# A change to a kernel

A Trainium2 kernel in raw Bass. Each change is traced through the code before it is run; then its result is given, and at the end why.

## The inputs

The reference program's inputs, by name, type and shape:

~~~text
x: float32 [100000, 64]
src: int32 [50000]
dst: int32 [50000]
edge_type_8: int32 [50000]
node_type_4: int32 [100000]
L0_gnn_k_lin: float32 [4, 64, 64]
L0_gnn_q_lin: float32 [4, 64, 64]
L0_gnn_v_lin: float32 [4, 64, 64]
L0_gnn_a_lin: float32 [4, 64, 64]
L0_gnn_rel_att: float32 [8, 64, 64]
L0_gnn_rel_msg: float32 [8, 64, 64]
L0_gnn_rel_pri: float32 [8]
L0_gnn_skip: float32 [4]
L1_gnn_proj_cosim: float32 [64, 64]
L1_gnn_W_ffn: float32 [64, 64]
L1_gnn_b_ffn: float32 [64]
L2_gnn_W0: float32 [64, 128]
L2_gnn_b0: float32 [128]
L2_gnn_W1: float32 [128, 64]
L2_gnn_b1: float32 [64]
L3_gnn_Wq: float32 [64, 64]
L3_gnn_bq: float32 [64]
L3_gnn_Wk: float32 [64, 64]
L3_gnn_bk: float32 [64]
L3_gnn_Wv: float32 [64, 64]
L3_gnn_bv: float32 [64]
L3_gnn_Wo: float32 [64, 64]
L3_gnn_bo: float32 [64]
L3_gnn_Wf: float32 [64, 64]
L3_gnn_bf: float32 [64]
L3_gnn_gamma: float32 [64]
L3_gnn_beta: float32 [64]
~~~

## The kernel

This version passes the check below. Parts that the changes do not touch are left out, as marked.

~~~python
from contextlib import ExitStack
import numpy as np
import concourse.bass as bass
from concourse import mybir
P = 128
D = 64
NODES = 100000
EDGES = 50000
GE = 512
TU = GE // P
U = 3
NG = -(-EDGES // (GE * U)) * U
EP = NG * GE
CH = EP // P
GN = 1024
RN = GN // P
NP = NG * GN
PADN = NODES
TW = 68
FAR = 8388608.0
BIG = 1.7e38
# ... lines 22 to 27 stand in the diff
ACT = mybir.ActivationFunctionType
AX = mybir.AxisListType.X
CONST_COLS = [("ident", 128), ("ones", 128), ("heads", 128), ("types", 4), ("rels", 4), ("less_rels", 4), ("eps", 1)]
# ... lines 31 to 46 left out
class Step:
    def __init__(self, n, k, s, u):
        self.n, self.k, self.s, self.u = n, k, s, u
# ... lines 50 to 53 left out
    def first(self):
# ... lines 55 to 58 left out
def wait(eng, sem, value, passed=None):
    if isinstance(value, int) and value <= 0:
        return
    eng.wait_ge(sem, value)
    if passed is not None and not isinstance(value, int):
        eng.sem_inc(passed, 1)
class Chain:
    def __init__(self, eng, sem, step, per):
        self.eng, self.sem, self.base, self.per, self.i = eng, sem, step.n * per, per, 0
# ... lines 68 to 72 left out
    def put(self, ins):
        self.i += 1
        assert self.i <= self.per
        ins.then_inc(self.sem, 1)
# ... lines 77 to 80 left out
class Norm:
    def __init__(self, sb, sem, name, rows):
        self.rows = rows
        self.sum = sb(f"{name}_sum", [P, rows], F32)
        self.cent = sb(f"{name}_cent", [P, rows, D], F32)
        self.sq = sb(f"{name}_sq", [P, rows, D], F32)
        self.ss = sb(f"{name}_ss", [P, rows], F32)
        self.std = sb(f"{name}_std", [P, rows], F32)
        self.rstd = sb(f"{name}_rstd", [P, rows], F32)
        self.centered = sem(f"{name}_centered")
        self.squared = sem(f"{name}_squared")
        self.summed = sem(f"{name}_summed")
        self.rooted = sem(f"{name}_rooted")
        self.chain = sem(f"{name}_chain")
    def over(self, small):
        return small[:, :].unsqueeze(2).broadcast_to([P, self.rows, D])
    def total(self, v, x):
        return v.tensor_reduce(self.sum[:, :], x, AX, ALU.add)
    def shift(self, v, x):
        v.scalar_tensor_tensor(out=self.cent[:, :, :], in0=self.over(self.sum), scalar=-1.0 / D, in1=x,
                               op0=ALU.mult, op1=ALU.add).then_inc(self.centered, 1)
# ... lines 102 to 104 left out
    def square(self, a, st):
        a.wait_ge(self.centered, st.n + 1)
        wait(a, self.summed, st.n)
        a.activation(self.sq[:, :, :], self.cent[:, :, :], ACT.Square).then_inc(self.squared, 1)
    def sum_squares(self, a, st):
        a.wait_ge(self.centered, st.n + 1)
# ... lines 111 to 126 left out
class Scope:
    def __init__(self, nc, ctx, tag):
        self.nc, self.ctx, self.tag, self.used = nc, ctx, tag, []
        ctx.callback(self.clear)
# ... lines 131 to 134 left out
    def sb(self, name, shape, dt=F32):
        return self.ctx.enter_context(self.nc.sbuf_tensor(f"{self.tag}_{name}", shape, dt))
    def ps(self, name, shape, dt=F32):
        return self.ctx.enter_context(self.nc.psum_tensor(f"{self.tag}_ps_{name}", shape, dt))
    def sem(self, name):
        self.used.append(self.nc.alloc_semaphore(f"{self.tag}_s_{name}"))
        return self.used[-1]
# ... lines 142 to 153 left out
def build(nc, x, node_type, src_idx, dst_idx, etype_row, dst_row, chunk_id, edge_id, consts, weights, out):
# ... lines 155 to 163 left out
    e.SD = dram("sd", [EP, D])
# ... lines 165 to 173 left out
    e.first_edge = dram("first_edge", [EP])
    with ExitStack() as ctx:
        keep = Scope(nc, ctx, "keep")
        e.pe_passed, e.sp_passed, e.pool_passed = [keep.sem(f"{n}_passed") for n in ("pe", "sp", "pool")]
        e.cst = keep.sb("consts", [P, CONST_W])
        e.wts = keep.sb("weights", [P, WEIGHT_W])
        e.C = {n: e.cst[:, a:b] for n, (a, b) in CONST_AT.items()}
# ... lines 181 to 187 left out
        e.gather0 = keep.sb("gather0", [P, NG, 2 * TU], I32)
# ... lines 189 to 195 left out
        e.idxsd = keep.sb("idxsd", [P, CH], I32)
        e.idx2 = keep.sb("idx2", [P, CH], I32)
# ... lines 198 to 209 stand in the diff
    UT = 9
    NB = -(-CH // P)
    with ExitStack() as ctx:
# ... lines 213 to 226 left out
        dstf = s.sb("dstf", [P, NG, TU])
        types = s.sb("types", [P, NG * RN], I32)
        row = [s.sb(f"row{i}", [P, RN, TW]) for i in range(UT)]
        xin = [s.sb(f"x{i}", [P, RN, D]) for i in range(UT)]
        pt = s.ps("pt", [P, P])
        pc = s.ps("pc", [P, 1])
        ps_major = [s.ps(f"major{i}", [P, CH]) for i in range(3)]
# ... lines 234 to 239 left out
        with nc.Block() as block:
# ... lines 241 to 271 left out
            def _(act):
# ... lines 273 to 280 left out
                for i in range(UT):
                    act.wait_ge(row_out[i], 16 * (NG // UT))
# ... lines 283 to 359 left out
class Dense:
    PARTS = 4
    def __init__(self, s, e, first, count, tight=False):
        self.s, self.e, self.first, self.count, self.tight = s, e, first, count, tight
        slots = lambda name: [s.sb(f"d{name}_{i}", [P, RN, D]) for i in range(U)]
        one = lambda name: s.sb(f"d{name}", [P, RN, D])
        self.xin, self.x2b, self.h2, self.x3, self.h3, self.x4 = [slots(n) for n in ("x", "x2b", "h2", "x3", "h3", "x4")]
        self.x2, self.hx, self.f1 = one("x2"), one("hx"), one("f1")
        self.h2t, self.h3t = s.sb("dh2t", [P, GE]), s.sb("dh3t", [P, GE])
        self.hid = s.sb("dhid", [P, 2, GE])
        self.ps_t2 = s.ps("dt2", [P, GE])
        self.ps_t3 = self.ps_t2 if tight else s.ps("dt3", [P, GE])
        self.ps_hid = [s.ps("dhid0", [P, GE])]
        self.ps_hid.append(self.ps_hid[0] if tight else s.ps("dhid1", [P, GE]))
        self.ps_m, self.ps_h = s.ps("dm", [P, RN, D]), s.ps("dh", [P, RN, 2, D])
        self.n2, self.n3, self.n4 = s.norm("dn2", RN), s.norm("dn3", RN), s.norm("dn4", RN)
        self.x_in, self.h2_out, self.h3_out, self.x4_out = [s.sems(n) for n in ("dxi", "dh2o", "dh3o", "dx4o")]
        (self.x2_done, self.x2b_done, self.h2_done, self.x3_done, self.h3_done, self.hx_done, self.x4_done, self.f1_done,
         self.g1_done) = [s.sem(n) for n in ("dx2", "dx2b", "dh2", "dx3", "dh3", "dhx", "dx4", "df1", "dg1")]
        self.t2, self.t2_kept, self.hid_ready, self.hid_kept, self.m_ready = [
            s.sem(n) for n in ("dt2", "dt2k", "dhidr", "dhidk", "dmr")]
        self.t3, self.t3_kept, self.h_ready = [s.sem(n) for n in ("dt3", "dt3k", "dhr")]
        self.rows = lambda b: b.unsqueeze(1).broadcast_to([P, RN, D])
# ... lines 383 to 386 left out
    def steps(self):
        return self.count + 4
    def sync(self, sp, st):
        if self.on(st):
            wait(sp, self.x2b_done, st.n - (U - 1), self.e.sp_passed)
            sp.dma_start(self.xin[st.s][:, :, :], node_rows(self.e.x, self.at(st))).then_inc(self.x_in[st.s], 16)
        b = st.back(2)
        if self.on(b):
            wait(sp, self.h2_done, b.n + 1, self.e.sp_passed)
            sp.dma_start(node_rows(self.e.U2, self.at(b) + EP), self.h2[b.s][:, :, :]).then_inc(self.h2_out[b.s], 16)
        b = st.back(4)
        if self.on(b):
            wait(sp, self.h3_done, b.n + 1, self.e.sp_passed)
            sp.dma_start(node_rows(self.e.U3, self.at(b) + EP), self.h3[b.s][:, :, :]).then_inc(self.h3_out[b.s], 16)
        b = st.back(6)
        if self.on(b):
            wait(sp, self.x4_done, b.n + 1, self.e.sp_passed)
            sp.dma_start(node_rows(self.e.out, self.at(b)), self.x4[b.s][:, :, :]).then_inc(self.x4_out[b.s], 16)
    def sync_end(self, sp):
        for sems in (self.h2_out, self.h3_out, self.x4_out):
            for i in range(U):
                wait(sp, sems[i], 16 * len(range(i, self.count, U)), self.e.sp_passed)
    def vector(self, v, st, part):
        e, d, f, g = self.e, st, st.back(2), st.back(4)
        n2, n3, n4 = self.n2, self.n3, self.n4
        if part == 0:
# ... lines 413 to 419 left out
            if self.on(f):
                v.wait_ge(self.x3_done, f.n + 1)
                n3.total(v, self.x3[f.s][:, :, :]).then_inc(n3.chain, 1)
            if self.on(d):
                v.wait_ge(self.x_in[d.s], 16 * (d.k + 1))
                v.tensor_tensor(self.x2[:, :, :], self.xin[d.s][:, :, :], self.rows(e.relu_b[:, :]), ALU.add).then_inc(self.x2_done, 1)
        if part == 1:
# ... lines 427 to 436 left out
            if self.on(d):
                v.wait_ge(self.x2_done, d.n + 1)
                n2.total(v, self.x2[:, :, :]).then_inc(n2.chain, 1)
# ... lines 440 to 442 left out
        if part == 2:
            if self.on(f):
                n3.sumsq(v, f)
            if self.on(d):
                wait(v, self.x3_done, d.n - (U - 1))
                v.tensor_tensor(self.x2b[d.s][:, :, :], self.x2[:, :, :], self.rows(e.W["b1_row"]), ALU.add).then_inc(self.x2b_done, 1)
# ... lines 449 to 468 left out
    def scalar(self, a, st, part):
        e, d, f, g, d1, f1 = self.e, st, st.back(2), st.back(4), st.back(1), st.back(3)
        eps = e.C["eps"]
        def scale_rows(n, h, b, out, done):
            a.wait_ge(n.chain, 2 * b.n + 2)
            wait(a, out[b.s], 16 * b.k)
            for j in range(RN):
                m = a.activation(h[b.s][:, j, :], n.cent[:, j, :], ACT.Relu, scale=n.rstd[:, j:j + 1])
            m.then_inc(done, 1)
        if part == 0:
            if self.on(g):
                a.wait_ge(self.h_ready, g.n + 1)
                wait(a, self.n4.summed, g.n)
                a.activation(self.n4.sq[:, :, :], self.ps_h[:, :, 0, :], ACT.Square).then_inc(self.n4.squared, 1)
                self.n4.root(a, g, eps)
        if part == 1:
            if self.on(f):
                self.n3.square(a, f)
            if self.on(d1):
                a.wait_ge(self.t2, d1.n + 1)
                a.copy(self.h2t[:, :], self.ps_t2[:, :]).then_inc(self.t2_kept, 1)
            if self.on(f1):
                a.wait_ge(self.t3, f1.n + 1)
                a.copy(self.h3t[:, :], self.ps_t3[:, :]).then_inc(self.t3_kept, 1)
        if part == 2:
            if self.on(f):
                self.n3.root(a, f, eps)
            if self.on(d1):
                for half in range(2):
                    a.wait_ge(self.hid_ready, 2 * d1.n + half + 1)
                    a.activation(self.hid[:, half, :], self.ps_hid[half][:, :], ACT.Relu, bias=e.W["b0"]).then_inc(self.hid_kept, 1)
            if self.on(d):
                self.n2.square(a, d)
        if part == 3:
            if self.on(f):
                scale_rows(self.n3, self.h3, f, self.h3_out, self.h3_done)
            if self.on(d):
                self.n2.root(a, d, eps)
                scale_rows(self.n2, self.h2, d, self.h2_out, self.h2_done)
    def tensor(self, pe, st, part):
        e, d, f = self.e, st.back(1), st.back(3)
        passed = e.pe_passed
        def turn(ps, rows):
            for c in range(4):
                m = pe.transpose(ps[:, c * P:(c + 1) * P], rows[:, 2 * c:2 * c + 2, :].rearrange("p a f -> p (a f)"),
                                 e.C["ident"])
            return m
        if part == 0:
            if self.on(d):
                wait(pe, self.h2_done, d.n + 1, passed)
                wait(pe, self.t2_kept, d.n, passed)
                if self.tight:
                    wait(pe, self.t3_kept, f.n, passed)
                turn(self.ps_t2, self.h2[d.s]).then_inc(self.t2, 1)
            if self.on(f):
                wait(pe, self.h3_done, f.n + 1, passed)
                wait(pe, self.t3_kept, f.n, passed)
                if self.tight:
                    wait(pe, self.t2_kept, min(d.n + 1, self.count), passed)
                turn(self.ps_t3, self.h3[f.s]).then_inc(self.t3, 1)
        if part == 1:
            if self.on(d):
                wait(pe, self.t2_kept, d.n + 1, passed)
                for half in range(2):
                    if self.tight:
                        wait(pe, self.hid_kept, 2 * d.n + half, passed)
                    else:
                        wait(pe, self.hid_kept, 2 * (d.n - 1) + half + 1, passed)
                    pe.matmul(self.ps_hid[half][:, :], e.W["w0"][64 * half:64 * half + 64, :],
                              self.h2t[64 * half:64 * half + 64, :], start=True, stop=True).then_inc(self.hid_ready, 1)
        if part == 2:
            if self.on(f):
                wait(pe, self.t3_kept, f.n + 1, passed)
                wait(pe, self.hx_done, f.n, passed)
                wait(pe, self.f1_done, f.n, passed)
                for bank in range(2):
                    pe.matmul(self.ps_h[:, 4 * bank:4 * bank + 4, :, :], e.C["ones"][0:1, :], self.e.bias_h[0:1, :, :, :],
# ... lines 546 to 550 left out
        if part == 3:
            if self.on(d):
# ... lines 553 to 556 left out
                    m = pe.matmul(self.ps_m[:, j, :], self.hid[:, a, c * P:(c + 1) * P], e.W["w1"],
                                  start=(j == 0), stop=(j == RN - 1), skip_group_check=True)
# ... lines 559 to 564 stand in the diff
        den = Dense(s, e, 0, count)
        ptr_out = s.sem("ptr_out")
        with nc.Block() as block:
            @block.gpsimd
            def _(pool):
                pairs = e.T0.rearrange("n (a b) -> (n a) b", b=2)
                for n in range(count):
                    wait(pool, den.x2_done, n, e.pool_passed)
                    for c in range(CH * n // count, CH * (n + 1) // count):
                        pool.indirect_dma_start(pairs, bass.IndirectOffsetOnAxis(ap=e.scat_ptr[:, c:c + 1], axis=0),
                                                e.ptr_pay[:, c, :], None, bounds_check=NP * TW // 2 - 1,
                                                oob_is_err=False).then_inc(ptr_out, 16)
                wait(pool, ptr_out, 16 * CH, e.pool_passed)
            @block.sync
            def _(sp):
                for n in range(count + 6):
                    den.sync(sp, den.step(n))
                den.sync_end(sp)
            @block.vector
            def _(v):
                for n in range(den.steps()):
                    for part in range(den.PARTS):
                        den.vector(v, den.step(n), part)
            @block.scalar
            def _(a):
                for n in range(den.steps()):
                    for part in range(den.PARTS):
                        den.scalar(a, den.step(n), part)
            @block.tensor
            def _(pe):
                for n in range(den.steps()):
                    for part in range(den.PARTS):
                        den.tensor(pe, den.step(n), part)
def scores(nc, e):
    with ExitStack() as ctx:
# ... lines 600 to 605 left out
        rest = s.sb("rest", [P, REST])
        rested = s.sem("rested")
# ... lines 608 to 612 left out
        prod = s.sb("prod", [D, GE])
        lmajor = s.sb("lmajor", [P, CH])
        lrows = s.sb("lrows", [P, NB, P])
        ps_t = s.ps("t", [P, 4, GE])
        ps_q, ps_kv, ps_r, ps_l = s.ps("q", [P, GE]), s.ps("kv", [P, GE]), s.ps("r", [D, GE]), s.ps("l", [P, TU])
        nrm = s.norm("n", R)
        gathered, et_in, h_out, xd_out, v_out = [s.sems(n) for n in ("g", "et", "ho", "xd", "vo")]
# ... lines 620 to 622 left out
        q_used, r_ready, kv_kept, prod_done, l_ready, l_kept = [s.sem(n) for n in ("qu", "rr", "kvk", "pd", "lr", "lk")]
        ptr_c = s.sem("ptr")
        with nc.Block() as block:
            @block.gpsimd
            def _(pool):
                def body(st):
# ... lines 629 to 633 left out
                    for u in range(R):
                        pool.indirect_dma_start(xg[i][:, u, :], None, e.T0,
                                                bass.IndirectOffsetOnAxis(ap=e.gather0[:, b.n, u:u + 1], axis=0),
                                                bounds_check=NP - 1, oob_is_err=False).then_inc(gathered[i], 16)
                        wait(pool, rested, b.n * R + u)
                        pool.memset(rest[:, :], 0.0).then_inc(rested, 1)
                run_groups(pool, body, U, 0)
            @block.sync
            def _(sp):
                def body(st):
                    if st.on():
                        wait(sp, q_used, st.n - (U - 1), e.sp_passed)
                        sp.dma_start(et[st.s][:, :], over_parts(e.etype_row, st.n * GE, P)).then_inc(et_in[st.s], 16)
                        wait(sp, gathered[st.s], 16 * R * (st.k + 1), e.sp_passed)
                        sp.dma_start(edge_rows(e.XD, st.n * GE, TW), xg[st.s][:, TU:R, :]).then_inc(xd_out[st.s], 16)
                    b = st.back(1)
                    if b.on():
                        wait(sp, h_done, b.n + 1, e.sp_passed)
                        sp.dma_start(edge_rows(e.U1, b.n * GE + EP), hid[b.s][:, 0:TU, :]).then_inc(h_out[b.s], 16)
# ... lines 653 to 662 left out
                for sems in (xd_out, h_out, v_out):
                    for i in range(U):
                        wait(sp, sems[i], 16 * (NG // U), e.sp_passed)
            @block.vector
            def _(v):
                def body(st):
# ... lines 669 to 673 left out
                    if st.on():
                        v.wait_ge(gathered[st.s], 16 * R * (st.k + 1))
# ... lines 676 to 785 left out
def softmax(nc, e):
    with ExitStack() as ctx:
# ... lines 788 to 796 left out
        ps_a, ps_b, ps_c = s.ps("a", [1, P]), s.ps("b", [1, P]), s.ps("c", [P, 1])
# ... lines 798 to 800 left out
        with nc.Block() as block:
# ... lines 802 to 827 left out
            def _(v):
# ... lines 829 to 833 left out
                def seg_scan(i, val, pre, x, is_max):
                    rev = slice(None, None, -1 if i % 2 else 1)
                    same = e.segn if i % 2 else e.segc
# ... lines 837 to 891 left out
def attend(nc, e):
    with ExitStack() as ctx:
# ... lines 894 to 897 left out
        same = [s.sb(f"same{i}", [D, GE]) for i in range(U)]
# ... lines 899 to 902 left out
        agg = [s.sb(f"agg{i}", [D, GE]) for i in range(U)]
# ... lines 904 to 909 left out
        ps_m, ps_y, ps_t = [s.ps(f"m{i}", [D, GE]) for i in range(U)], s.ps("y", [P, TU, 4, D]), s.ps("t", [P, GE])
        nrm = s.norm("n", TU)
        v_in, et_in, al_in, same_in, xd_in, h_out, xh_out = [s.sems(n) for n in ("v", "et", "al", "sa", "xd", "ho", "xho")]
        vx_low, vx_high, m_ready, am_done, agg_done, y_ready, y_sel, y2_done, y1_done, x1_done, h_done, turned, kept, oh_done, eq_off, eq_done = [
            s.sem(n) for n in ("vxl", "vxh", "mr", "am", "ag", "yr", "ys", "y2", "y1", "x1", "h", "tu", "kept", "oh", "eo", "ed")]
        with nc.Block() as block:
# ... lines 916 to 959 left out
            def _(v):
                def body(st):
# ... lines 962 to 990 left out
                    if b.on():
# ... lines 992 to 994 left out
                        wait(v, agg_done, b.n)
# ... lines 996 to 1003 left out
                    if b.on():
# ... lines 1005 to 1007 left out
                        v.tensor_tensor_scan(agg[i][:, :], same[i][:, :], am[:, :],
                                             0.0 if b.first() else agg[(i - 1) % U][:, GE - 1:GE],
                                             ALU.mult, ALU.add).then_inc(agg_done, 1)
                run_groups(v, body, U, 5)
            @block.scalar
            def _(a):
                def body(st):
                    g, t = st.back(5), st.back(6)
                    if t.on():
# ... lines 1017 to 1019 left out
                        a.copy(xh[t.s][:, :], ps_t[:, :]).then_inc(kept, 1)
# ... lines 1021 to 1027 left out
                    if st.on():
# ... lines 1029 to 1035 left out
                        a.activation(eq[i][:, :, :], eq[i][:, :, :], ACT.Relu, bias=e.C["ones"][:, 0:1], scale=-1.0).then_inc(eq_done, 1)
# ... lines 1037 to 1039 left out
                for sems in (h_out, xh_out):
                    for i in range(U):
                        a.wait_ge(sems[i], 16 * (NG // U))
            @block.tensor
            def _(pe):
                def body(st):
# ... lines 1046 to 1053 left out
                    if t.on():
                        wait(pe, h_done, t.n + 1, e.pe_passed)
                        wait(pe, kept, t.n, e.pe_passed)
                        for u in range(TU):
                            m = pe.transpose(ps_t[:, u * P:(u + 1) * P], hx[t.s][:, u, :], e.C["ident"])
                        m.then_inc(turned, 1)
                    if f.on():
                        wait(pe, agg_done, f.n + 1, e.pe_passed)
                        wait(pe, y_sel, f.n, e.pe_passed)
                        for u in range(TU):
                            m = pe.matmul(ps_y[:, u, :, :], agg[f.s][:, u * P:(u + 1) * P],
# ... lines 1065 to 1068 left out
def gather(pool, table, idx_all, gat, gathered, st, pos, rows, rest=None, rested=None):
    i = st.s
    for u in range(TU):
        c = pos * TU + u
        pool.indirect_dma_start(gat[i][:, u, :], None, table,
                                bass.IndirectOffsetOnAxis(ap=idx_all[:, c:c + 1], axis=0),
                                bounds_check=rows - 1, oob_is_err=False).then_inc(gathered[i], 16)
# ... lines 1076 to 1082 stand in the diff
        hd = [s.sb(f"hd{i}", [D, GE]) for i in range(U)]
        same = [s.sb(f"same{i}", [D, GE]) for i in range(U)]
        lastv = s.sb("lastv", [D, GE])
        hb = [s.sb(f"hb{i}", [D, GE]) for i in range(U)]
        prod = [s.sb(f"prod{i}", [D, GE]) for i in range(U)]
        diff = s.sb("diff", [D, GE])
# ... lines 1089 to 1091 left out
        sdr = [s.sb(f"sdr{i}", [P, TU, D]) for i in range(U)]
        nacc = s.sb("nacc", [P, 2, NG])
# ... lines 1094 to 1102 stand in the diff
        p_ready, relu_done, c_ready, c_kept, b_ready, b_kept, sq1, sq2 = [
            s.sem(n) for n in ("pr", "rd", "cr", "ck", "br", "bk", "sq1", "sq2")]
        cleared, fin, tot_done, n_ready, gate_done, rooted, clip_done = [
            s.sem(n) for n in ("clr", "fin", "td", "nr", "gd", "rt", "cl")]
        pos = lambda st: st.n * -1 + (NG - 1)
        with nc.Block() as block:
            @block.gpsimd
            def _(pool):
                def body(st):
                    wait(pool, turned, st.n - (U - 1), e.pool_passed)
                    wait(pool, sq1, st.n - (U - 1), e.pool_passed)
                    gather(pool, e.U1, e.idx1, hs, gathered, st, pos(st), 2 * EP)
                run_groups(pool, body, U, 0)
            @block.sync
            def _(sp):
                def body(st):
                    if st.on():
# ... lines 1120 to 1122 left out
                        sp.dma_start(same[i][:, :], over_parts(e.same_next, at, D)).then_inc(same_in[i], 16)
                    b = st.back(4)
# ... lines 1125 to 1131 stand in the diff
            def _(v):
                v.memset(nacc[D:P, :, :], 0.0).then_inc(cleared, 1)
                def body(st):
                    b = st.back(1)
# ... lines 1136 to 1142 stand in the diff
                        v.wait_ge(same_in[i], 16 * (st.k + 1))
                        v.scalar_tensor_tensor(out=lastv[:, :], in0=same[i][:, :], scalar=-1.0, in1=hd[i][:, :],
                                               op0=ALU.add, op1=ALU.mult).then_inc(last_done, 1)
                    if b.on():
                        v.wait_ge(diff_done, b.n + 1)
                        v.tensor_tensor_scan(sd[b.s][:, ::-1], same[b.s][:, ::-1], diff[:, ::-1],
                                             0.0 if b.first() else sd[(b.s - 1) % U][:, 0:1],
                                             ALU.mult, ALU.add).then_inc(sd_done, 1)
                    if st.on():
                        v.wait_ge(last_done, st.n + 1)
                        wait(v, sq2, st.n - (U - 1))
                        v.tensor_tensor_scan(hb[i][:, ::-1], same[i][:, ::-1], lastv[:, ::-1],
# ... lines 1155 to 1166 stand in the diff
                    ins.then_inc(fin, 1)
                    v.wait_ge(fin, n[0])
                v.wait_ge(sq1, NG)
                v.wait_ge(sq2, NG)
# ... lines 1171 to 1175 left out
                v.wait_ge(c_kept, NG)
# ... lines 1177 to 1181 left out
            def _(a):
                def body(st):
                    b = st.back(2)
                    if b.on():
                        a.wait_ge(p_ready, b.n + 1)
                        a.activation(act[:, :], ps_p[:, :], ACT.Relu).then_inc(relu_done, 1)
                    if st.on():
                        a.wait_ge(gathered[st.s], 16 * TU * (st.k + 1))
                        wait(a, sq1, st.n)
                        a.activation(junk_s[:, :, :], hs[st.s][:, :, :], ACT.Square,
                                     accum_out=nacc[:, 0, bass.ds(st.n, 1)]).then_inc(sq1, 1)
                    if b.on():
                        a.wait_ge(b_ready, b.n + 1)
                        wait(a, sd_out[b.s], 16 * b.k)
                        a.copy(sdr[b.s][:, :, :], ps_b[:, :, :]).then_inc(b_kept, 1)
                    if st.on():
                        a.wait_ge(hb_done, st.n + 1)
                        wait(a, sq2, st.n)
                        a.activation(junk_d[:, :], hb[st.s][:, :], ACT.Square,
                                     accum_out=nacc[0:D, 1, bass.ds(st.n, 1)]).then_inc(sq2, 1)
# ... lines 1202 to 1209 stand in the diff
                a.activation(e.gate[:, :], e.gate[:, :], ACT.Exp).then_inc(gate_done, 1)
            @block.tensor
            def _(pe):
                def body(st):
                    b = st.back(2)
                    if b.on():
                        wait(pe, prod_done, b.n + 1, e.pe_passed)
                        wait(pe, relu_done, b.n, e.pe_passed)
                        pe.matmul(ps_p[:, :], e.W["proj"][0:D, :], prod[b.s][:, :], start=True, stop=True).then_inc(p_ready, 1)
                        wait(pe, sd_done, b.n + 1, e.pe_passed)
                        wait(pe, b_kept, b.n, e.pe_passed)
                        for u in range(TU):
                            m = pe.transpose(ps_b[:, u, :], sd[b.s][:, u * P:(u + 1) * P], e.C["ident"][0:D, 0:D])
                        m.then_inc(b_ready, 1)
# ... lines 1224 to 1232 stand in the diff
                        wait(pe, c_kept, b.n, e.pe_passed)
                        for u in range(TU):
# ... lines 1235 to 1248 stand in the diff
        x1 = [s.sb(f"x1{i}", [D, GE]) for i in range(U)]
        agg = [s.sb(f"agg{i}", [D, GE]) for i in range(U)]
# ... lines 1251 to 1258 stand in the diff
            s.sem(n) for n in ("gm", "tu", "ag", "fr", "rd", "xd", "xr", "hd")]
        with nc.Block() as block:
            @block.gpsimd
# ... lines 1262 to 1268 stand in the diff
                def body(st):
                    b = st.back(1)
                    if b.on():
                        wait(sp, agg_done, b.n - (U - 1), e.sp_passed)
                        sp.dma_start(same[b.s][:, :], over_parts(e.same_prev, b.n * GE, D)).then_inc(same_in[b.s], 16)
# ... lines 1274 to 1277 left out
                    b = st.back(5)
# ... lines 1279 to 1285 stand in the diff
            def _(v):
                def body(st):
                    b, f, g = st.back(2), st.back(4), st.back(6)
# ... lines 1289 to 1307 stand in the diff
                        wait(v, x2_out[f.s], 16 * f.k)
                        wait(v, x_ready, f.n - (U - 1))
                        v.tensor_tensor(x2[f.s][:, :], ffn[f.s][:, :], x1[f.s][:, :], ALU.add).then_inc(x2_done, 1)
                    if g.on():
                        nrm.sumsq(v, g)
                    if st.on():
                        i = st.s
                        v.wait_ge(gathered[i], 16 * TU * (st.k + 1))
                        wait(v, turned, st.n - (U - 1))
                        v.tensor_tensor(gm[i][:, :, :], gat[i][:, :, :],
                                        e.gate[:, bass.ds(st.n * TU, TU)].unsqueeze(2).broadcast_to([P, TU, D]),
                                        ALU.mult).then_inc(gm_done, 1)
                    if g.on():
                        nrm.recip(v, c, g)
# ... lines 1322 to 1328 stand in the diff
                    b, g = st.back(3), st.back(6)
                    if g.on():
                        nrm.square(a, g)
                        nrm.root(a, g, e.C["eps"])
                    if b.on():
                        a.wait_ge(f_ready, b.n + 1)
                        wait(a, x2_done, b.n - (U - 1))
                        a.activation(ffn[b.s][:, :], ps_f[:, :], ACT.Relu, bias=e.W["bffn"][0:D, :]).then_inc(relu_done, 1)
# ... lines 1337 to 1343 stand in the diff
            def _(pe):
                def body(st):
                    d, f, x = st.back(1), st.back(3), st.back(5)
# ... lines 1347 to 1355 stand in the diff
                        wait(pe, relu_done, f.n, e.pe_passed)
# ... lines 1357 to 1367 stand in the diff
        rest = s.sb("rest", [P, REST])
        rested = s.sem("rested")
        gat = [s.sb(f"gat{i}", [P, TU, D]) for i in range(U)]
        own = [s.sb(f"own{i}", [P, TU, D]) for i in range(U)]
        same = [s.sb(f"same{i}", [D, GE]) for i in range(U)]
        x2 = [s.sb(f"x2{i}", [D, GE]) for i in range(U)]
        agg = [s.sb(f"agg{i}", [D, GE]) for i in range(U)]
# ... lines 1375 to 1379 left out
        ps_t = [s.ps(f"t{i}", [D, GE]) for i in range(U)]
        ps_o, ps_1, ps_2, ps_x, ps_h = (s.ps("o", [D, GE]), s.ps("h1", [P, GE]), s.ps("h2", [D, GE]),
                                        s.ps("x", [P, TU, D]), s.ps("h", [P, GE]))
        last = s.sb("last", [P, CH])
        nrm = s.norm("n", TU)
        gathered, own_in, same_in, x2_in, h_out, xh_out = [s.sems(n) for n in ("g", "own", "sa", "x2", "ho", "xo")]
        t_ready, o_ready, agg_done, hh_done, h1_ready, hid_done, h2_ready, x3_done = [
            s.sem(n) for n in ("tr", "or", "ag", "hh", "h1", "hid", "h2", "x3")]
        x_ready, x_kept, h_done, hx_turned, kept, last_done = [s.sem(n) for n in ("xr", "xk", "hd", "ht", "kp", "ld")]
        with nc.Block() as block:
# ... lines 1390 to 1396 left out
            def _(sp):
                def body(st):
                    if st.on():
# ... lines 1400 to 1402 left out
                        wait(sp, agg_done, st.n - (U - 1), e.sp_passed)
                        sp.dma_start(same[i][:, :], over_parts(e.same_prev, at, D)).then_inc(same_in[i], 16)
                    b = st.back(2)
                    if b.on():
                        wait(sp, x3_done, b.n - (U - 1), e.sp_passed)
                        sp.dma_start(x2[b.s][:, :], e.X2T[:, bass.ds(b.n * GE, GE)]).then_inc(x2_in[b.s], 16)
                run_groups(sp, body, U, 2)
            @block.vector
            def _(v):
                v.tensor_scalar(last[:, :], e.scat_ptr[:, :], FAR, None, ALU.is_lt).then_inc(last_done, 1)
                v.wait_ge(last_done, 1)
                def body(st):
# ... lines 1415 to 1432 left out
                    if b.on():
# ... lines 1434 to 1436 left out
                        v.tensor_tensor_scan(agg[i][:, :], same[i][:, :], ps_t[i][:, :],
                                             0.0 if b.first() else agg[(i - 1) % U][:, GE - 1:GE],
                                             ALU.mult, ALU.add).then_inc(agg_done, 1)
                    if g.on():
                        nrm.sumsq(v, g)
                    if b.on():
                        v.wait_ge(agg_done, b.n + 1)
                        v.wait_ge(o_ready, b.n + 1)
                        wait(v, h1_ready, b.n - (U - 1))
                        v.tensor_tensor(hh[i][:, :], ps_o[:, :], agg[i][:, :], ALU.add).then_inc(hh_done, 1)
# ... lines 1447 to 1453 left out
            def _(a):
# ... lines 1455 to 1475 left out
                for sems in (h_out, xh_out):
                    for i in range(U):
                        a.wait_ge(sems[i], 16 * (NG // U))
            @block.tensor
            def _(pe):
                def body(st):
# ... lines 1482 to 1492 left out
                    if st.on():
                        i = st.s
                        wait(pe, gathered[i], 16 * TU * (st.k + 1), e.pe_passed)
# ... lines 1496 to 1516 left out
def heads(nc, e):
    with ExitStack() as ctx:
        s = Scope(nc, ctx, "hd")
        gat = [s.sb(f"gat{i}", [P, TU, D]) for i in range(U)]
        xl = [s.sb(f"xl{i}", [P, GE]) for i in range(U)]
        same = [s.sb(f"same{i}", [P, GE]) for i in range(U)]
# ... lines 1523 to 1526 left out
        prod = s.sb("prod", [D, GE])
# ... lines 1528 to 1537 left out
        ps_t, ps_q, ps_k, ps_v, ps_s = s.ps("t", [D, GE]), s.ps("q", [D, GE]), s.ps("k", [D, GE]), s.ps("v", [D, GE]), s.ps("s", [P, GE])
        ps_h = [s.ps(f"h{i}", [P, TU, 2 * D]) for i in range(U)]
        nrm = s.norm("n", TU)
        gathered, xl_in, same_in, x4_out = [s.sems(n) for n in ("g", "xl", "sa", "xo")]
# ... lines 1542 to 1718 left out
    put = lambda name, a: c.__setitem__((slice(0, a.shape[0]), slice(*CONST_AT[name])), a)
# ... lines 1720 to 1730 left out
    def put(name, a, row=0, col=0):
        a = np.asarray(a)
        at = WEIGHT_AT[name][0] + col
        w[row:row + a.shape[0], at:at + a.shape[1]] = a
# ... lines 1735 to 1805 left out
~~~

## The check

Each version is built for the chip and then run in the instruction-level simulator with its race detector on. The run must end, and the outputs must be finite and agree with the reference within bounds. A version can fail by a data race, a semaphore race, a deadlock, NaN or inf, wrong values, a read of memory that it has not written, or a refusal by the build. The simulator fills memory that was never written with NaN and refuses most reads of bytes that still belong to an earlier tile.

## Change 1, to the kernel above

~~~diff
--- before.py
+++ after.py
@@ -22,6 +22,8 @@
 EPS = 1e-5
 LAST = 2
 REST = 128
+IN_DF = 22
+IN_PR = 23
 F32 = mybir.dt.float32
 I32 = mybir.dt.int32
 ALU = mybir.AluOpType
@@ -198,12 +200,12 @@
         e.segc = keep.sb("segc", [P, CH])
         e.segn = keep.sb("segn", [P, CH])
         tables(nc, e, dst_row, chunk_id, edge_id, src_idx, dst_idx, node_type, consts, weights)
-        dense(nc, e, NG)
+        dense(nc, e, NG - IN_DF - IN_PR)
         scores(nc, e)
         softmax(nc, e)
         attend(nc, e)
-        difference(nc, e)
-        propagate(nc, e)
+        difference(nc, e, NG - IN_DF - IN_PR, IN_DF)
+        propagate(nc, e, NG - IN_PR, IN_PR)
         mlp(nc, e)
         heads(nc, e)
 def tables(nc, e, dst_row, chunk_id, edge_id, src_idx, dst_idx, node_type, consts, weights):
@@ -559,6 +561,23 @@
                 m.then_inc(self.m_ready, 1)
     def step(self, n):
         return Step(n, n // U, n % U, U)
+class Hosted:
+    def __init__(self, den):
+        self.den = den
+    def beside(self, emit, n):
+        step, part = n // Dense.PARTS, n % Dense.PARTS
+        if step < self.den.steps():
+            emit(self.den.step(step), part)
+    def rest(self, emit, n):
+        for n in range(n, self.den.steps() * Dense.PARTS):
+            self.beside(emit, n)
+    def sync(self, sp, n):
+        if n % Dense.PARTS == 0 and n // Dense.PARTS < self.den.count + 6:
+            self.den.sync(sp, self.den.step(n // Dense.PARTS))
+    def sync_rest(self, sp, n):
+        for n in range(n, (self.den.count + 6) * Dense.PARTS):
+            self.sync(sp, n)
+        self.den.sync_end(sp)
 def dense(nc, e, count):
     with ExitStack() as ctx:
         s = Scope(nc, ctx, "den")
@@ -1076,7 +1095,7 @@
         if rest is not None:
             wait(pool, rested, st.n * TU + u)
             pool.memset(rest[:, :], 0.0).then_inc(rested, 1)
-def difference(nc, e):
+def difference(nc, e, first, count):
     with ExitStack() as ctx:
         s = Scope(nc, ctx, "df")
         hs = [s.sb(f"hs{i}", [P, TU, D]) for i in range(U)]
@@ -1094,9 +1113,11 @@
         ntot = s.sb("ntot", [P, 2])
         nsq = s.sb("nsq", [P, 2])
         scale = s.sb("scale", [P, 1])
-        ps_t = [s.ps(f"t{i}", [D, GE]) for i in range(U)]
-        ps_p, ps_c, ps_b = s.ps("p", [D, GE]), s.ps("c", [P, TU]), s.ps("b", [P, TU, D])
-        ps_n = s.ps("n", [P, 2])
+        ps_t, ps_p, ps_bcn = s.ps("t", [D, GE]), s.ps("p", [D, GE]), s.ps("bcn", [P, GE])
+        ps_b = ps_bcn[:, 0:TU * D].rearrange("p (u f) -> p u f", f=D)
+        ps_c, ps_n = ps_bcn[:, TU * D:TU * D + TU], ps_bcn[:, TU * D + TU:TU * D + TU + 2]
+        hosted = Hosted(Dense(s, e, first, count, tight=True))
+        den = hosted.den
         gathered, hd_in, same_in, sd_out = [s.sems(n) for n in ("g", "hd", "sa", "so")]
         turned, last_done, hb_done, prod_done, diff_done, sd_done = [
             s.sem(n) for n in ("tu", "ld", "hb", "pd", "dd", "sdd")]
@@ -1125,7 +1146,9 @@
                     if b.on():
                         wait(sp, b_kept, b.n + 1, e.sp_passed)
                         sp.dma_start(edge_rows(e.SD, pos(b) * GE), sdr[b.s][:, :, :]).then_inc(sd_out[b.s], 16)
+                    hosted.sync(sp, st.n)
                 run_groups(sp, body, U, 4)
+                hosted.sync_rest(sp, NG + 4)
                 for i in range(U):
                     wait(sp, sd_out[i], 16 * (NG // U), e.sp_passed)
             @block.vector
@@ -1136,7 +1159,7 @@
                     if b.on():
                         v.wait_ge(turned, b.n + 1)
                         wait(v, b_ready, b.n - (U - 1))
-                        v.tensor_tensor(diff[:, :], ps_t[b.s][:, :], hb[b.s][:, :], ALU.subtract).then_inc(diff_done, 1)
+                        v.tensor_tensor(diff[:, :], ps_t[:, :], hb[b.s][:, :], ALU.subtract).then_inc(diff_done, 1)
                     if st.on():
                         i = st.s
                         v.wait_ge(hd_in[i], 16 * (st.k + 1))
@@ -1155,12 +1178,14 @@
                                              0.0 if st.first() else hb[(i - 1) % U][:, 0:1],
                                              ALU.mult, ALU.subtract).then_inc(hb_done, 1)
                     if b.on():
-                        v.tensor_tensor(prod[b.s][:, :], ps_t[b.s][:, :], hb[b.s][:, :], ALU.mult).then_inc(prod_done, 1)
+                        v.tensor_tensor(prod[b.s][:, :], ps_t[:, :], hb[b.s][:, :], ALU.mult).then_inc(prod_done, 1)
                     if st.on():
                         v.wait_ge(hb_done, st.n + 1)
                     if b.on():
                         v.wait_ge(sd_done, b.n + 1)
+                    hosted.beside(lambda step, part: den.vector(v, step, part), st.n)
                 run_groups(v, body, U, 1)
+                hosted.rest(lambda step, part: den.vector(v, step, part), NG + 1)
                 n = [0]
                 def link(ins):
                     n[0] += 1
@@ -1202,8 +1227,10 @@
                     if b.on():
                         a.wait_ge(c_ready, b.n + 1)
                         a.copy(e.gate[:, bass.ds(pos(b) * TU, TU)], ps_c[:, :]).then_inc(c_kept, 1)
+                    hosted.beside(lambda step, part: den.scalar(a, step, part), st.n)
                 a.wait_ge(cleared, 1)
                 run_groups(a, body)
+                hosted.rest(lambda step, part: den.scalar(a, step, part), NG + LAST)
                 a.wait_ge(n_ready, 1)
                 a.activation(nsq[:, :], ps_n[:, :], ACT.Sqrt).then_inc(rooted, 1)
                 a.wait_ge(clip_done, 1)
@@ -1224,9 +1251,9 @@
                     if st.on():
                         i = st.s
                         wait(pe, gathered[i], 16 * TU * (st.k + 1), e.pe_passed)
-                        wait(pe, prod_done, st.n - (U - 1), e.pe_passed)
+                        wait(pe, prod_done, st.n, e.pe_passed)
                         for u in range(TU):
-                            m = pe.transpose(ps_t[i][:, u * P:(u + 1) * P], hs[i][:, u, :], e.C["ident"])
+                            m = pe.transpose(ps_t[:, u * P:(u + 1) * P], hs[i][:, u, :], e.C["ident"])
                         m.then_inc(turned, 1)
                     if b.on():
                         wait(pe, relu_done, b.n + 1, e.pe_passed)
@@ -1235,14 +1262,14 @@
                             m = pe.matmul(ps_c[:, u:u + 1], act[:, u * P:(u + 1) * P], e.C["ones"][0:D, 0:1],
                                           start=(u == 0), stop=(u == TU - 1), skip_group_check=True)
                         m.then_inc(c_ready, 1)
+                    hosted.beside(lambda step, part: den.tensor(pe, step, part), st.n)
                 run_groups(pe, body)
+                hosted.rest(lambda step, part: den.tensor(pe, step, part), NG + LAST)
                 wait(pe, tot_done, 1, e.pe_passed)
                 pe.matmul(ps_n[:, :], e.C["ones"], ntot[:, :], start=True, stop=True).then_inc(n_ready, 1)
-def propagate(nc, e):
+def propagate(nc, e, first, count):
     with ExitStack() as ctx:
         s = Scope(nc, ctx, "pr")
-        rest = s.sb("rest", [P, REST])
-        rested = s.sem("rested")
         gat = [s.sb(f"gat{i}", [P, TU, D]) for i in range(U)]
         gm = [s.sb(f"gm{i}", [P, TU, D]) for i in range(U)]
         same = [s.sb(f"same{i}", [D, GE]) for i in range(U)]
@@ -1251,8 +1278,9 @@
         ffn = [s.sb(f"ffn{i}", [D, GE]) for i in range(U)]
         x2 = [s.sb(f"x2{i}", [D, GE]) for i in range(U)]
         h2 = [s.sb(f"h2{i}", [P, TU, D]) for i in range(U)]
-        ps_t, ps_x = [s.ps(f"t{i}", [D, GE]) for i in range(U)], [s.ps(f"x{i}", [P, TU, D]) for i in range(U)]
-        ps_f = s.ps("f", [D, GE])
+        ps_t, ps_f, ps_x = s.ps("t", [D, GE]), s.ps("f", [D, GE]), s.ps("x", [P, 2, TU, D])
+        hosted = Hosted(Dense(s, e, first, count, tight=True))
+        den = hosted.den
         nrm = s.norm("n", TU)
         gathered, same_in, x1_in, x2_out, h2_out = [s.sems(n) for n in ("g", "sa", "x1", "x2", "h2")]
         gm_done, turned, agg_done, f_ready, relu_done, x2_done, x_ready, h_done = [
@@ -1262,7 +1290,7 @@
             def _(pool):
                 def body(st):
                     wait(pool, gm_done, st.n - (U - 1), e.pool_passed)
-                    gather(pool, e.SD, e.idxsd, gat, gathered, st, st.n, EP, rest, rested)
+                    gather(pool, e.SD, e.idxsd, gat, gathered, st, st.n, EP)
                 run_groups(pool, body, U, 0)
             @block.sync
             def _(sp):
@@ -1279,7 +1307,9 @@
                     if b.on():
                         wait(sp, x2_done, b.n + 1, e.sp_passed)
                         sp.dma_start(e.X2T[:, bass.ds(b.n * GE, GE)], x2[b.s][:, :]).then_inc(x2_out[b.s], 16)
+                    hosted.sync(sp, st.n)
                 run_groups(sp, body, U, 5)
+                hosted.sync_rest(sp, NG + 5)
                 for i in range(U):
                     wait(sp, x2_out[i], 16 * (NG // U), e.sp_passed)
             @block.vector
@@ -1289,19 +1319,19 @@
                     c = Chain(v, nrm.chain, g, 2)
                     if g.on():
                         v.wait_ge(x_ready, g.n + 1)
-                        c.put(nrm.total(v, ps_x[g.s][:, :, :]))
+                        c.put(nrm.total(v, ps_x[:, g.n % 2, :, :]))
                     if b.on():
                         i = b.s
                         v.wait_ge(turned, b.n + 1)
                         v.wait_ge(same_in[i], 16 * (b.k + 1))
                         wait(v, agg_done, b.n)
                         wait(v, f_ready, b.n - (U - 1))
-                        v.tensor_tensor_scan(agg[i][:, :], same[i][:, :], ps_t[i][:, :],
+                        v.tensor_tensor_scan(agg[i][:, :], same[i][:, :], ps_t[:, :],
                                              0.0 if b.first() else agg[(i - 1) % U][:, GE - 1:GE],
                                              ALU.mult, ALU.add).then_inc(agg_done, 1)
                     if g.on():
                         c.join()
-                        nrm.shift(v, ps_x[g.s][:, :, :])
+                        nrm.shift(v, ps_x[:, g.n % 2, :, :])
                     if f.on():
                         v.wait_ge(relu_done, f.n + 1)
                         v.wait_ge(x1_in[f.s], 16 * (f.k + 1))
@@ -1322,7 +1352,9 @@
                         wait(v, h2_out[g.s], 16 * g.k)
                         nrm.relu_to(v, h2[g.s][:, :, :]).then_inc(h_done, 1)
                         c.end()
+                    hosted.beside(lambda step, part: den.vector(v, step, part), st.n)
                 run_groups(v, body, U, 6)
+                hosted.rest(lambda step, part: den.vector(v, step, part), NG + 6)
             @block.scalar
             def _(a):
                 def body(st):
@@ -1337,7 +1369,9 @@
                     if g.on():
                         a.wait_ge(h_done, g.n + 1)
                         a.dma_start(edge_rows(e.U2, g.n * GE), h2[g.s][:, :, :]).then_inc(h2_out[g.s], 16)
+                    hosted.beside(lambda step, part: den.scalar(a, step, part), st.n)
                 run_groups(a, body, U, 6)
+                hosted.rest(lambda step, part: den.scalar(a, step, part), NG + 6)
                 for i in range(U):
                     a.wait_ge(h2_out[i], 16 * (NG // U))
             @block.tensor
@@ -1347,9 +1381,9 @@
                     if d.on():
                         i = d.s
                         wait(pe, gm_done, d.n + 1, e.pe_passed)
-                        wait(pe, agg_done, d.n - (U - 1), e.pe_passed)
+                        wait(pe, agg_done, d.n, e.pe_passed)
                         for u in range(TU):
-                            m = pe.transpose(ps_t[i][:, u * P:(u + 1) * P], gm[i][:, u, :], e.C["ident"])
+                            m = pe.transpose(ps_t[:, u * P:(u + 1) * P], gm[i][:, u, :], e.C["ident"])
                         m.then_inc(turned, 1)
                     if f.on():
                         wait(pe, agg_done, f.n + 1, e.pe_passed)
@@ -1357,11 +1391,13 @@
                         pe.matmul(ps_f[:, :], e.W["ffnT"][0:D, :], agg[f.s][:, :], start=True, stop=True).then_inc(f_ready, 1)
                     if x.on():
                         wait(pe, x2_done, x.n + 1, e.pe_passed)
-                        wait(pe, nrm.centered, x.n - (U - 1), e.pe_passed)
+                        wait(pe, nrm.centered, x.n - 1, e.pe_passed)
                         for u in range(TU):
-                            m = pe.transpose(ps_x[x.s][:, u, :], x2[x.s][:, u * P:(u + 1) * P], e.C["ident"][0:D, 0:D])
+                            m = pe.transpose(ps_x[:, x.n % 2, u, :], x2[x.s][:, u * P:(u + 1) * P], e.C["ident"][0:D, 0:D])
                         m.then_inc(x_ready, 1)
+                    hosted.beside(lambda step, part: den.tensor(pe, step, part), st.n)
                 run_groups(pe, body, U, 5)
+                hosted.rest(lambda step, part: den.tensor(pe, step, part), NG + 5)
 def mlp(nc, e):
     with ExitStack() as ctx:
         s = Scope(nc, ctx, "ml")
~~~

### Trace

1. Hunks in order.
- Constants: `IN_DF = 22`, `IN_PR = 23`.
- Calls: `dense` takes 99-45 = 54 groups, `difference` gets (54, 22), `propagate` gets (76, 23).
- `Hosted`: emits one part of a Dense step per outer body.
- `difference` PSUM: `ps_t` goes from three tensors to one; `ps_b`, `ps_c`, `ps_n` become slices of `ps_bcn`; a tight `Dense` is added.
- `difference` queues: `beside` or `sync` closes each body and `rest` follows; `prod_done` is now awaited at `st.n`.
- `propagate`: `rest` and `rested` are removed; there is one `ps_t`, `ps_x` is [P,2,TU,D], and a tight `Dense` is added; `agg_done` is awaited at `d.n`, `centered` at `x.n - 1`; the four queues get hosted parts.

2. Coverage. NG = ceil(50000/1536)*3 = 99. Ranges 0..53, 54..75 and 76..98 cover every node group once. The mapping `self.at(st)` is left out; `first` is stored for it. The U2 rows are written in `dense`, `difference` and `propagate`, all before `mlp`. Nothing is missing here.

3. PSUM space. `ps_t` [64,512] fp32 is 2 KiB, one bank; `ps_p` one; `ps_bcn` one. Tight Dense: `ps_t2` one (shared with t3), `ps_hid[0]` one (shared), `ps_m` 8*64*4 = 2 KiB one, `ps_h` 4 KiB two. That makes 3 + 5 = 8 banks. In `propagate`, `ps_x` is 2*4*64*4 = 2048 bytes, one bank, so again 8. It fits. The SBUF total cannot be formed from the printed lines.

4. Removed `rest`: `gather` tests `if rest is not None` before it waits on `rested`, so no orphan wait is left.

5. Single `ps_t` in `difference`. PE body n waits `prod_done >= n`, so prod of group n-1 has been computed; the subtraction of the same group sits earlier on the Vector queue, before the prod instruction. Vector body n makes prod n-1 after `turned >= n`, from PE body n-1. Vector body n asks nothing of PE body n, so this wait by itself closes no cycle.

6. Shared bank `ps_bcn`. PE transposes into `ps_b` and raises `b_ready`, then waits `relu_done >= b.n+1` and `c_kept >= b.n` before the matmul into `ps_c`. The Scalar copy of `ps_b` starts after `b_ready` and raises `b_kept`, which PE does not await before `ps_c`. For b.n = 0 the Scalar read of columns 0..255 and the PE write of columns 256..259 can overlap in one bank. The Trainium skill's PSUM page calls a same bank and quadrant access by two engines a collision even at different addresses. This is a possible conflict from body 2 onward, dependent on timing.

7. `ps_x` in `propagate`: `centered >= x.n-1` leaves group x.n-1 perhaps still being read in its half while PE writes the other half of the same bank. This has the same character as step 6; by address the halves are disjoint.

8. Does the hosted order close a cycle? The Vector, Scalar and PE queues run body(n), then piece n, which is part n%4 of step n//4. For PE and Scalar in `difference`, Scalar body n opens with `a.wait_ge(p_ready, b.n + 1)`, b = n-2, hence p_ready >= n-1. PE raises it to n-1 in PE body n, after PE piece n-1. Therefore any PE piece m that waits for Scalar piece m+1 is stuck.

9. PE part 1, tight. The code is `wait(pe, self.hid_kept, 2 * d.n + half, passed)` with d = back(1). First trip with d on: step 1, d.n = 0, part 1, so piece 5. It waits `t2_kept >= 1`; Scalar part 1 of step 1 supplies that in Scalar piece 5, with d1 = back(1) = 0. Scalar body 5 wants p_ready >= 4, which PE body 5 already raised, since it precedes PE piece 5. So `h2t` is filled. Half 0 waits for 0, which returns at once, and the matmul raises `hid_ready` to 1. Half 1 waits `hid_kept >= 1`.

10. Who raises `hid_kept` to 1? Only Scalar part 2: `a.activation(self.hid[:, half, :], ...).then_inc(self.hid_kept, 1)` with d1.n = 0 in step 1, that is Scalar piece 6. It follows Scalar body 6. Body 6 has b.n = 4 and waits p_ready >= 5. PE has run bodies 0..5, with b.n = 0..3, so p_ready = 4. The fifth increment is in PE body 6, behind the half 1 wait in PE piece 5. PE waits for Scalar piece 6, Scalar waits for PE body 6: a closed cycle with no timing in it.

11. Could Scalar overtake? The Trainium skill gives ScalarE strict FIFO, and a queued wait holds what follows. PE may pull only weight loads ahead; matmuls stay in program order, so the `p_ready` matmul of body 6 cannot pass. The `beside` call is the last line of both bodies, so placement does not help. The body of `run_groups` is left out; `n // Dense.PARTS` and the comparison with `steps()` need an ordinary integer, and the trace takes it as that.

12. Is this already present in `dense`? There `tight` is False: half 1 waits `2*(d.n-1)+half+1`, which is 0 for d.n = 0, and no outer body stands between parts. There Scalar goes straight from part 1 to part 2. The tight waits run for the first time in this version.

13. A second instance: PE part 0 of step 3 (piece 12), f.n = 0, waits `t2_kept >= min(2+1, 22) = 3`, supplied by Scalar piece 13, after Scalar body 13, which wants p_ready >= 12 from PE body 13. It is the same cycle, reached only if the first were absent. `propagate` repeats the pattern once its groups flow: Scalar body m waits `f_ready >= m-2`, raised in PE body m. At m = 6, with PE in piece 5, it needs f_ready >= 4 while PE body 5 has brought it to 3.

14. Weighing. The hang at PE piece 5 of `difference` is certain on every schedule. The bank overlap in step 6 starts a few bodies earlier but is only possible, and its operands are disjoint by address. A build refusal would rest on unseen parts. The forecast is that execution stops in `difference`, PE waiting on `hid_kept` and Scalar on `p_ready`, with the shared banks as the second risk.

Verdict before the run: it deadlocks (chance of passing: 5 in 100).

### Result

The version failed with a data race.

~~~text
PsumBankConflict: PSUM bank conflict (core 0): PE WRITE(df_ps_bcn) and the earlier Activation READ(df_ps_bcn) both use PSUM bank 2, partitions 0-31, and nothing orders them: the earlier instruction is Activation instruction #2902 and engine PE is only synchronized with Activation instructions through #2900.
Prior Instruction I-36054 : ACT TensorCopy wait:S[df_s_br]>=1 out=[dt.float32@df_sdr0_set:[[256, 128], [1, 256]]] in=[dt.float32@df_ps_bcn_set:[[512, 128], [1, 256]]]  update:S[df_s_bk]++1
Current Instruction I-38288 :  PE Matmult wait:S[df_s_rd]>=1 out=[dt.float32@df_ps_bcn_set+256:[[512, 128], [1, 1]]] in=[dt.float32@keep_consts_set+128:[[397, 64], [1, 1]], dt.float32@df_act_set:[[512, 64], [1, 128]]] start_tensor_calc=True stop_tensor_calc=False tile_size=(64, 128) tile_position=(0, 0) 
~~~

## Trying a fix

Step 6 found it: I-36054, the Activation copy `df_sdr0` from `df_ps_bcn`, against PE I-38288 writing column 256 of bank 2 before `b_kept`. The reverse order and step 7's `ps_x` need bank waits too, and `ps_n` gets one as well; steps 10 and 13 still close cycles, so tight Dense pieces must move.

~~~diff
--- before.py
+++ after.py
@@ -523,4 +523,5 @@
                     wait(pe, self.t3_kept, f.n, passed)
                 turn(self.ps_t2, self.h2[d.s]).then_inc(self.t2, 1)
+        if part == (1 if self.tight else 0):
             if self.on(f):
                 wait(pe, self.h3_done, f.n + 1, passed)
@@ -529,8 +530,8 @@
                     wait(pe, self.t2_kept, min(d.n + 1, self.count), passed)
                 turn(self.ps_t3, self.h3[f.s]).then_inc(self.t3, 1)
-        if part == 1:
+        if part in (1, 2):
             if self.on(d):
                 wait(pe, self.t2_kept, d.n + 1, passed)
-                for half in range(2):
+                for half in ((part - 1,) if self.tight else range(2 * (2 - part))):
                     if self.tight:
                         wait(pe, self.hid_kept, 2 * d.n + half, passed)
@@ -1246,4 +1247,5 @@
                         wait(pe, sd_done, b.n + 1, e.pe_passed)
                         wait(pe, b_kept, b.n, e.pe_passed)
+                        wait(pe, c_kept, b.n, e.pe_passed)
                         for u in range(TU):
                             m = pe.transpose(ps_b[:, u, :], sd[b.s][:, u * P:(u + 1) * P], e.C["ident"][0:D, 0:D])
@@ -1258,5 +1260,5 @@
                     if b.on():
                         wait(pe, relu_done, b.n + 1, e.pe_passed)
-                        wait(pe, c_kept, b.n, e.pe_passed)
+                        wait(pe, b_kept, b.n + 1, e.pe_passed)
                         for u in range(TU):
                             m = pe.matmul(ps_c[:, u:u + 1], act[:, u * P:(u + 1) * P], e.C["ones"][0:D, 0:1],
@@ -1266,4 +1268,5 @@
                 run_groups(pe, body)
                 hosted.rest(lambda step, part: den.tensor(pe, step, part), NG + LAST)
+                wait(pe, c_kept, NG, e.pe_passed)
                 wait(pe, tot_done, 1, e.pe_passed)
                 pe.matmul(ps_n[:, :], e.C["ones"], ntot[:, :], start=True, stop=True).then_inc(n_ready, 1)
@@ -1392,5 +1395,5 @@
                     if x.on():
                         wait(pe, x2_done, x.n + 1, e.pe_passed)
-                        wait(pe, nrm.centered, x.n - 1, e.pe_passed)
+                        wait(pe, nrm.centered, x.n, e.pe_passed)
                         for u in range(TU):
                             m = pe.transpose(ps_x[:, x.n % 2, u, :], x2[x.s][:, u * P:(u + 1) * P], e.C["ident"][0:D, 0:D])
~~~

Each PE write to `ps_bcn` now follows the Scalar read before it, and `ps_x` is written after the previous `centered`. With `tight`, `t3` moves to part 1 and half 1 to part 2, ahead of the `ps_h` matmuls, so PE waits only for Scalar pieces of its own number or lower. No memory is added. The main risk is a left-out Vector wait that crosses hosted pieces, above all `n4.root` in Scalar part 0, or another shared bank. Chance of passing: 68 in 100.

The patched version passed the check.

The run confirms that the patched version passes, though not on a chip. The patch cures the race by adding real order. No run tested the `ps_x`, `ps_n` or part hunks alone; the `ps_n` one guesses where left-out lines raise `tot_done`. "PE waits only for Scalar pieces of its own number or lower" also rests on left-out lines of PE parts 2 and 3. Given up: writing one half of `ps_x` during Vector's read of the other.

## Why change 1 failed

The rule that decides the case is in the message and in the Trainium skill's PSUM page: two engines on one bank and quadrant collide even at different addresses. The relu comes earlier on Activation than the copy, so `relu_done` does not cover it.

Before the change, `ps_c` and `ps_b` were separate PSUM tensors, so `c_kept` alone guarded `ps_c`.

On a chip an overlap raises `PSUM_COLLISION` and can spoil the read, so a chip is exposed too; not run.

The trace in hindsight. Step 14 went wrong. Step 6 had the exact pair, yet step 14 called it "only possible, and its operands are disjoint by address" and ranked the hang first. It assumed that the checker needs a timed overlap, as step 6 did with "dependent on timing". The conflict rule needs only a missing order in a shared bank, and that is missing on every schedule. Body 2 also comes before PE piece 5, so the race is met first.

Step 6 also missed the reverse direction: in body 3 PE writes `ps_b` after `b_kept` >= 1 and before any wait for `c_kept` >= 1, while Activation may still read `ps_c`.

The hang of steps 9 and 10 recounts correctly from the printed code. No run showed it: the first run stopped at the race, and the patched version moves the parts that would close the cycle. Step 7's `ps_x` conflict is likewise real by the code and was not shown by a run; PE body m could write one half while Vector body m still read the other. The patched version orders that pair as well.

To carry over. When separate PSUM tensors are merged into slices of one bank, check that any two accesses by different engines to the same partition quadrant of that bank are ordered, whichever slices they touch and whichever comes first. On a chip this includes two reads. Rank such a missing order by where it is first met, not by whether the addresses overlap.
